# A change to a kernel

A Trainium2 kernel in raw Bass. Each change is traced through the code before it is run; then its result is given, and at the end why.

## The inputs

From the reference program:

~~~python
kernel_name = 'mk_seq_postln_d1_jaxref_r8_9f8425'
~~~

The reference program's inputs, by name, type and shape:

~~~text
L0_attn_hidden_states: float32 [8, 512, 128]
L0_attn_Wq: float32 [128, 512]
L0_attn_Wk: float32 [128, 64]
L0_attn_Wv: float32 [128, 64]
L0_attn_Wo: float32 [256, 128]
L0_ffn_wqkv: float32 [2, 128, 1536]
L0_ffn_q_scale: float32 [2, 64]
L0_ffn_k_scale: float32 [2, 64]
L0_ffn_wo: float32 [2, 512, 128]
L0_ffn_ln_g: float32 [2, 128]
L0_ffn_ln_b: float32 [2, 128]
L0_ffn_w1: float32 [2, 128, 682]
L0_ffn_b1: float32 [2, 682]
L0_ffn_w2: float32 [2, 341, 128]
L0_ffn_b2: float32 [2, 128]
~~~

## The kernel

This version passes the check below. Parts that the changes do not touch are left out, as marked.

~~~python
from contextlib import ExitStack
import concourse.bass as bass
from concourse import mybir
ALU = mybir.AluOpType
ACT = mybir.ActivationFunctionType
F32 = mybir.dt.float32
F32R = mybir.dt.float32r
BF16 = mybir.dt.bfloat16
I32 = mybir.dt.int32
AX_X = mybir.AxisListType.X
P = 128
B, S, C = 8, 512, 128
TT = S // P
LN_EPS = 1e-5
H, KV, D = 8, 2, 32
G = H // KV
NQK = (H + KV) * D
NQKV = NQK + KV * D
RD = D // 4
SPLIT = 3 * D
SM_SCALE = float(D) ** -0.5
LAYERS, LH, LD, W = 2, 8, 64, 64
INNER = LH * LD
PAIRS = LH // 2
# ... lines 25 to 28 left out
HT = (HID + P - 1) // P
HSIZE = [min(P, HID - P * i) for i in range(HT)]
B1A, B1G, LNG, LNB, B2, NCOLS = 0, HT, 2 * HT, 2 * HT + 1, 2 * HT + 2, 2 * HT + 3
XW = S + 2
class Signal:
    def __init__(self, sem, per, lead=1, unit=1):
        self.sem, self.per, self.lead, self.unit = sem, per, lead, unit
    def at(self, n, k):
        return n * (self.per * self.unit) + (self.lead * self.per + k) * self.unit
    def past(self, n, k, back=1):
        return n * (self.per * self.unit) + ((self.lead - back) * self.per + k) * self.unit
class Chain:
    def __init__(self, engine, sig, n, passed=None):
        self.engine, self.sig, self.n, self.count, self.passed = engine, sig, n, 0, passed
    def add(self, instruction):
        self.count += 1
        instruction.then_inc(self.sig.sem, 1)
    def settle(self):
        self.engine.wait_ge(self.sig.sem, self.sig.at(self.n, self.count))
    def settle_apart(self):
        self.settle()
        self.engine.sem_inc(self.passed, 1)
    def __call__(self, instruction):
        self.add(instruction)
        self.settle()
def rsqrt_steps(dve, link, out, x, tmp, least):
    half, y, z = tmp
    link(dve.tensor_scalar(half, x, least, None, ALU.max))
    link(dve.tensor_scalar(y.bitcast(I32), half.bitcast(I32), 1, None, ALU.logical_shift_right))
    link(dve.tensor_scalar(z.bitcast(I32), y.bitcast(I32), -1.0, 1597463007.0, ALU.mult, ALU.add))
    link(dve.tensor_scalar(half, half, -0.5, None, ALU.mult))
    src = z
    for i in range(3):
        a, b = (y, out)
        link(dve.tensor_tensor(a, src, src, ALU.mult))
        link(dve.tensor_tensor(a, a, half, ALU.mult))
        dst = out if i == 2 else z
        link(dve.scalar_tensor_tensor(out=dst, in0=a, scalar=1.5, in1=src, op0=ALU.add, op1=ALU.mult))
        src = dst
RSQRT_LINKS = 13
def layernorm_steps(dve, link, src, out, stats, mv, rstd, tmp):
    for t in range(TT):
        link.add(dve.bn_stats(stats[:, t, :], src[:, t, :]))
    link.settle_apart()
    for t in range(TT):
        link.add(dve.bn_aggr(mv[:, t, :], stats[:, t, :]))
    link.settle()
    link(dve.tensor_scalar(rstd[:, 0, :], mv[:, :, 1], LN_EPS, None, ALU.add))
    rsqrt_steps(dve, link, rstd[:, 1, :], rstd[:, 0, :], tmp, 1e-30)
    for t in range(TT):
        link.add(dve.tensor_scalar(out[:, t, :], src[:, t, :], mv[:, t, 0:1], rstd[:, 1, t:t + 1],
                                   ALU.subtract, ALU.mult))
    link.settle_apart()
LAYERNORM_LINKS = 3 * TT + 1 + RSQRT_LINKS
def global_attention_block(nc, io, xtok, xs, ident):
    with ExitStack() as ctx:
        def sb(name, shape, dt=F32):
            return ctx.enter_context(nc.sbuf_tensor(name, shape, dt))
        signals = []
        def signal(name, per, lead=1, unit=1):
            s = Signal(ctx.enter_context(nc.semaphore(name)), per, lead, unit)
# ... lines 90 to 114 stand in the diff
        stats = sb("a_stats", [P, TT, 6])
        mv = sb("a_mv", [P, TT, 2])
        rstd = sb("a_rstd", [P, 2, TT])
        small = [sb(f"a_small{i}", [P, TT])[:] for i in range(3)]
        consts_in = ctx.enter_context(nc.semaphore("consts_in"))
        xtok_in = ctx.enter_context(nc.semaphore("xtok_in"))
# ... lines 121 to 138 stand in the diff
        mrow_ready = signal("mrow_ready", H)
# ... lines 140 to 370 stand in the diff
            return ctx.enter_context(nc.sbuf_tensor(name, shape, dt))
        signals = []
        def signal(name, per, lead=1, unit=1):
            s = Signal(ctx.enter_context(nc.semaphore(name)), per, lead, unit)
            signals.append(s)
            return s
        ps = ctx.enter_context(nc.psum_tensor("ps_b", [P, 8, 512], F32))
        wqkv = sb("b_wqkv", [P, 3 * INNER])
        wo = sb("b_wo", [P, PAIRS, C])
        w1 = sb("c_w1", [P, 2 * HID])
        w2 = sb("c_w2", [P, HT, C])
        cols = sb("c_cols", [P, NCOLS])
        qs = sb("b_qs", [P, 2, LD])
        xpos = sb("b_xpos", [P, TT, 2, 2, LD])
        tab = sb("b_tab", [P, TT, 2, 2, LD])
        mask = sb("b_mask", [P, 2, KW])
        maskb = sb("b_maskb", [P, 2, KW], BF16)
        identb = sb("b_identb", [P, P], BF16)
        hT = sb("b_hT", [P, S])
        qk = sb("b_qk", [P, TT, 2, INNER])
        rot = sb("b_rot", [P, TT, 2, INNER])
        v = sb("b_v", [P, TT + 1, INNER])
        sq = sb("b_sq", [P, 2, INNER])
        ss = sb("b_ss", [P, TT, 2, LH])
        rn = sb("b_rn", [P, TT, 2, LH])
        small = [sb(f"b_small{i}", [P, TT * 2 * LH])[:] for i in range(3)]
        qT = sb("b_qT", [P, PAIRS, S])
        kT = sb("b_kT", [P, PAIRS, W + S])
        NPB = 2
        NU = 2 * LH
        nmax = sb("b_nmax", [P, NU, 2])
        bias = sb("b_bias", [P, NU, 2])
        probs = sb("b_probs", [P, NPB, 2, 2 * P])
        den = sb("b_den", [P, NU, 2])
        rden = sb("b_rden", [P, NU, 2])
        pT = sb("b_pT", [P, NPB, 2, 2, P])
        oT = sb("b_oT", [P, PAIRS, S])
        hc = sb("c_hT", [P, S])
        hn = sb("c_hn", [P, TT, C])
        hg = sb("c_hg", [P, S])
        gelu = sb("c_gelu", [P, HT, S])
        mid = sb("c_mid", [P, HT, S])
# ... lines 413 to 417 left out
        consts_in = ctx.enter_context(nc.semaphore("b_consts_in"))
        consts_set = ctx.enter_context(nc.semaphore("b_consts_set"))
        passed = ctx.enter_context(nc.semaphore("b_passed"))
# ... lines 421 to 432 left out
        turned = signal("b_turned", 2 * PAIRS)
        turned_act = signal("b_turned_act", PAIRS)
        turned_dve = signal("b_turned_dve", PAIRS)
        s_done = signal("b_s_done", NU)
        max_ready = signal("b_max_ready", NU)
        bias_ready = signal("b_bias_ready", NU)
        exp_ready = signal("b_exp_ready", 2 * NU)
# ... lines 440 to 443 left out
        pv_done = signal("b_pv_done", NU)
        oT_ready = signal("b_oT_ready", PAIRS)
        wo_done = signal("b_wo_done", 1)
# ... lines 447 to 463 left out
        def _(sp):
            for s in signals:
                sp.sem_inc(s.sem, s.lead * s.per * s.unit)
            sp.dma_start(xpos[:], io["xpos"].rearrange("(t p) a b d -> p t a b d", p=P)).then_inc(consts_in, 16)
            sp.dma_start(mask[:], io["mask"]).then_inc(consts_in, 16)
            with sp.Fori(0, LAYERS) as l:
                n_end = l * B - 1
                sp.wait_ge(wo_done.sem, wo_done.at(n_end, 1))
                sp.wait_ge(tab_ready.sem, tab_ready.past(l, 6))
                sp.dma_start(wqkv[:], io["wqkv"][l]).then_inc(bw_loaded.sem, 16)
                sp.dma_start(wo[:], io["lwo"][l].rearrange("(a p) c -> p a c", p=P)).then_inc(bw_loaded.sem, 16)
                sp.dma_start(qs[:, 0, :], io["qs"][bass.ds(l, 1), :].to_broadcast([P, LD])).then_inc(bw_loaded.sem, 16)
                sp.dma_start(qs[:, 1, :], io["ks"][bass.ds(l, 1), :].to_broadcast([P, LD])).then_inc(bw_loaded.sem, 16)
                sp.wait_ge(x_out.sem, x_out.past(n_end, 2, 0))
                sp.dma_start(w1[:], io["w1"][l]).then_inc(cw_loaded.sem, 16)
                sp.dma_start(w2[:, 0:2, :], io["w2"][l, 0:2 * P].rearrange("(a p) c -> p a c", p=P)).then_inc(cw_loaded.sem, 16)
                sp.dma_start(w2[0:HSIZE[2], 2, :], io["w2"][l, 2 * P:HID]).then_inc(cw_loaded.sem, 16)
                sp.dma_start(cols[:], io["cols"][l]).then_inc(cw_loaded.sem, 16)
            out = io["out"].rearrange("b (t p) c -> b p t c", p=P)
            with sp.Fori(0, B) as n:
                sp.wait_ge(f_link.sem, f_link.at(n, f_link.per))
                sp.dma_start(out[n], hn[:]).then_inc(f_stored.sem, 16)
            sp.wait_ge(f_stored.sem, f_stored.at(B - 1, 1))
        @block.gpsimd
        def _(pool):
            pool.memset(v[:, 0, :], 0.0).then_inc(consts_set, 1)
            pool.memset(kT[:, :, 0:W], 0.0).then_inc(consts_set, 1)
            pool.memset(probs[:], 0.0).then_inc(consts_set, 1)
            pool.wait_ge(consts_in, 32)
            pool.tensor_copy(maskb[:], mask[:]).then_inc(consts_cast, 1)
            pool.tensor_copy(identb[:], ident[:]).then_inc(consts_cast, 1)
            with pool.Fori(0, LAYERS) as l:
                pool.wait_ge(bw_loaded.sem, bw_loaded.at(l, BW))
                pool.wait_ge(rot_link.sem, rot_link.at(l * B - 1, rot_link.per))
                hd = LD // 2
                for j in range(2):
                    s = qs[:, j:j + 1, :].to_broadcast([P, TT, LD])
                    pool.tensor_tensor(tab[:, :, j, 0, :], xpos[:, :, j, 0, :], s, ALU.mult).then_inc(tab_ready.sem, 1)
                    pool.tensor_tensor(tab[:, :, j, 1, 0:hd], xpos[:, :, j, 1, 0:hd], s[:, :, hd:LD], ALU.mult).then_inc(tab_ready.sem, 1)
                    pool.tensor_tensor(tab[:, :, j, 1, hd:LD], xpos[:, :, j, 1, hd:LD], s[:, :, 0:hd], ALU.mult).then_inc(tab_ready.sem, 1)
# ... lines 504 to 514 left out
        def _(pe):
# ... lines 516 to 519 left out
            def project(n):
                pe.wait_ge(h_ready.sem, h_ready.at(n, 1))
                for t in range(TT):
                    for j in range(3):
                        i = 3 * t + j
                        if i >= 4:
                            pe.wait_ge(proj_copied.sem, proj_copied.at(n, i - 3))
                            k = i - 4
                            if k % 3 < 2:
                                pe.wait_ge(sq_ready.sem, sq_ready.at(n, 2 * (k // 3) + k % 3 + 1))
                        elif i == 0:
                            pe.wait_ge(x_added.sem, x_added.past(n, 2))
                            pe.wait_ge(exp_ready.sem, exp_ready.past(n, 2 * NU))
                        pe.matmul(ps[:, i % 4, :], hT[:, t * P:(t + 1) * P], wqkv[:, j * INNER:(j + 1) * INNER],
                                  start=True, stop=True).then_inc(proj_done.sem, 1)
            def turn(n):
                for i in range(2 * PAIRS):
                    j, a = 1 - i // PAIRS, i % PAIRS
                    if i == 0:
                        pe.wait_ge(rot_link.sem, rot_link.at(n, rot_link.per))
                        pe.wait_ge(proj_copied.sem, proj_copied.at(n, 3 * TT))
                    if i == PAIRS:
                        pass
                    if i >= 4:
                        if i % 2:
                            pe.wait_ge(turned_dve.sem, turned_dve.at(n, (i - 4) // 2 + 1))
                        else:
                            pe.wait_ge(turned_act.sem, turned_act.at(n, (i - 4) // 2 + 1))
                    for t in range(TT):
                        last = pe.transpose(ps[:, i % 4, t * P:(t + 1) * P], qk[:, t, j, a * P:(a + 1) * P], ident[:])
                    last.then_inc(turned.sem, 1)
            def scores(n, u):
                h, tt = u // 2, 2 * (u % 2)
                a, r = h // 2, 64 * (h % 2)
                if u == 0:
                    pe.wait_ge(turned_act.sem, turned_act.at(n, PAIRS))
                    pe.wait_ge(turned_dve.sem, turned_dve.at(n, PAIRS))
                if u >= 2:
                    pe.wait_ge(exp_ready.sem, exp_ready.at(n, 2 * (u - 2) + 2))
                for k in range(2):
                    t = tt + k
                    out = ps[:, s_bank(u), k * KW:(k + 1) * KW]
                    pe.matmul(out, qT[r:r + LD, a, t * P:(t + 1) * P], kT[r:r + LD, a, t * P:t * P + KW],
                              start=True, stop=False)
                    last = pe.matmul(out, identb[:], maskb[:, 0 if t == 0 else 1, :], start=False, stop=True)
                last.then_inc(s_done.sem, 1)
            def turn_probs(n, u):
# ... lines 567 to 569 left out
                for k in range(2):
                    for m in range(2):
                        last = pe.transpose(ps[:, 2 + u % 2, (2 * k + m) * P:(2 * k + m + 1) * P],
                                            probs[:, u % NPB, k, m * P:(m + 1) * P], ident[:])
                last.then_inc(p_turned.sem, 1)
            def weighted(n, u):
                h, tt = u // 2, 2 * (u % 2)
                a, r = h // 2, 64 * (h % 2)
                pe.wait_ge(pT_ready.sem, pT_ready.at(n, u + 1))
                if u % 4 == 0:
                    if a >= 2:
                        pe.wait_ge(oT_ready.sem, oT_ready.at(n, a - 1))
                    else:
                        pe.wait_ge(oT_ready.sem, oT_ready.past(n, PAIRS))
                for k in range(2):
                    t = tt + k
                    out = ps[r:r + LD, 4 + a % 2, t * P:(t + 1) * P]
                    pe.matmul(out, v[:, t + 1, h * LD:(h + 1) * LD], pT[:, u % NPB, k, 1, :], start=True, stop=False)
                    last = pe.matmul(out, v[64:P, t, h * LD:(h + 1) * LD], pT[64:P, u % NPB, k, 0, :],
                                     start=False, stop=True)
                last.then_inc(pv_done.sem, 1)
            def out_project(n):
                pe.wait_ge(oT_ready.sem, oT_ready.at(n, PAIRS))
                pe.wait_ge(x_added.sem, x_added.past(n, 2))
                for a in range(PAIRS):
                    last = pe.matmul(ps[:, 6, :], wo[:, a, :], oT[:, a, :], start=(a == 0), stop=(a == PAIRS - 1))
                last.then_inc(wo_done.sem, 1)
            def feed_forward(n):
# ... lines 598 to 600 left out
                for t in range(TT):
                    last = pe.transpose(ps[:, 0, t * P:(t + 1) * P], hc[:, t * P:(t + 1) * P], ident[:])
                last.then_inc(hc_turned.sem, 1)
                pe.wait_ge(ln_link.sem, ln_link.at(n, ln_link.per))
                for t in range(TT):
                    last = pe.transpose(ps[:, 0, t * P:(t + 1) * P], hn[:, t, :], ident[:])
                last.then_inc(hn_turned.sem, 1)
                pe.wait_ge(hg_ready.sem, hg_ready.at(n, 1))
                for i in range(HT):
                    m = HSIZE[i]
                    for a in (1, 0):
                        bank = 1 + 2 * i + a
# ... lines 613 to 615 left out
                for i in range(HT):
# ... lines 617 to 620 left out
                    last = pe.matmul(ps[:, 7, :], w2[0:m, i, :], mid[0:m, i, :], start=(i == 0), stop=(i == HT - 1))
# ... lines 622 to 646 left out
            with pe.Fori(0, B) as n:
                pe.wait_ge(f_copied.sem, f_copied.at(n, 2))
                pe.wait_ge(f_link.sem, f_link.past(n, f_link.per))
                for t in range(TT):
                    last = pe.transpose(ps[:, 0, t * P:(t + 1) * P], hc[:, t * P:(t + 1) * P], ident[:])
# ... lines 652 to 723 left out
        def _(dve):
# ... lines 725 to 727 left out
            with dve.Fori(0, LAYERS) as l:
                dve.wait_ge(tab_ready.sem, tab_ready.at(l, 6))
                dve.sem_inc(passed, 1)
                with dve.Fori(0, B) as b:
# ... lines 732 to 745 left out
                    for j in range(2):
                        x = qk[:, :, j, :].rearrange("p t (h d) -> p t h d", d=LD)
                        r = rot[:, :, j, :].rearrange("p t (h d) -> p t h d", d=LD)
                        cos = tab[:, :, j, 0:1, :].to_broadcast([P, TT, LH, LD])
# ... lines 750 to 818 left out
        ident = ctx.enter_context(nc.sbuf_tensor("ident_sb", [P, P], F32))
        xtok = ctx.enter_context(nc.sbuf_tensor("xtok", [P, B * TT, C], F32))
        xs = ctx.enter_context(nc.sbuf_tensor("xs", [P, B, XW], F32))
# ... lines 822 to 829 left out
    rope = np.stack([np.concatenate([c, c], 1), np.concatenate([-s, s], 1)], 1).astype(f)
    half = np.arange(0, LD, 2, dtype=f)
# ... lines 832 to 836 left out
    scale = (base[None, :] ** power[:, None]).astype(f)
    c, s = np.cos(fr), np.sin(fr)
    two = lambda a, b: np.concatenate([a, b], 1)
# ... lines 840 to 843 left out
    seen = (j <= i) & (j >= i - W)
# ... lines 845 to 856 left out
    cols = np.zeros((LAYERS, P, NCOLS), np.float32)
# ... lines 858 to 861 left out
    for at, name in ((LNG, "L0_ffn_ln_g"), (LNB, "L0_ffn_ln_b"), (B2, "L0_ffn_b2")):
# ... lines 863 to 866 left out
    io = {k: nc.dram_tensor("in_" + k, a.shape, mybir.dt.from_np(a.dtype), kind="ExternalInput").ap()
          for k, a in arrays.items()}
# ... lines 869 to 872 left out
~~~

## The check

Each version is built for the chip and then run in the instruction-level simulator with its race detector on. The run must end, and the outputs must be finite and agree with the reference within bounds. A version can fail by a data race, a semaphore race, a deadlock, NaN or inf, wrong values, a read of memory that it has not written, or a refusal by the build. The simulator fills memory that was never written with NaN and refuses most reads of bytes that still belong to an earlier tile. The race detector takes semaphore waits and drains, with what follows from them, as order. Queue order serves between TensorE's matmuls and transposes, except in the row-tile case below; on another engine it does not order a compute instruction's write after an earlier compute instruction's read, whatever the distance. It also counts as data races, when nothing orders them, two engines on one PSUM bank and 32-partition quadrant, reads included; two matmuls from different row tiles of one tiling mode into one bank and quadrant; and two Pool instructions in which different Q7 cores both read or both write the same 16 partitions, the cores being counted from each operand's start partition. A wait on an engine's compute instruction covers its earlier compute instructions. Most reads of SBUF or PSUM bytes last written under another tensor's name are refused, padding included.

## Change 1, to the kernel above

~~~diff
--- before.py
+++ after.py
@@ -90,25 +90,46 @@
             signals.append(s)
             return s
         ps = ctx.enter_context(nc.psum_tensor("ps_a", [P, 8, 512], F32))
-        S_BANK, ST_BANK, GATE_BANKS, O_BANK, DEN_BANK, MISC = 0, 2, (4, 7), 5, 6, 7
-        NST = 3
+        S_BANK, ST_BANK, HEAD_BANK, O_BANK, DEN_BANK, TAIL_BANK = 0, 2, 4, 5, 6, 7
+        NST = 2
+        NH = H + KV
+        HEAD = [("xT", 0)] + [("qkv", t) for t in range(TT)] + [("gate", g) for g in range(KV)]
+        HEAD += [("turn", H + g) for g in range(KV)] + [("turn", h) for h in range(H)]
+        NP = len(HEAD)
+        PIECE = {piece: k for k, piece in enumerate(HEAD)}
+        FIRST_TURN = PIECE["turn", H]
+        SLOTS = {
+            0: [(0, ("turn", 6)), None, (0, ("turn", 7))],
+            1: [(1, ("xT", 0)), (1, ("qkv", 0)), (1, ("qkv", 1))],
+            2: [(1, ("qkv", 2)), (1, ("qkv", 3)), None],
+            3: [(1, ("gate", 0)), None, None],
+            4: [(1, ("gate", 1)), None, None],
+            5: [(1, ("turn", H)), (1, ("turn", H + 1)), (1, ("turn", 0))],
+            6: [(1, ("turn", 1)), (1, ("turn", 2)), (1, ("turn", 3))],
+            7: [(1, ("turn", 4)), (1, ("turn", 5)), None],
+        }
+        WEIGHTED = {5: (0, 0, [0]), 6: (0, 0, [1]), 7: (0, 0, [2]), 0: (1, 0, [3]),
+                    1: (1, 1, [0, 1]), 2: (1, 1, [2]), 3: (1, 1, [3])}
+        OUT_COPY = {0: 0, 3: 1}
         wqkv = sb("a_wqkv", [P, NQKV])
         wgate = sb("a_wgate", [P, H * D])
         wo = sb("a_wo", [P, KV, C])
         rope = sb("a_rope", [P, TT, 2, RD])
         ones32 = sb("a_ones32", [P, D])
         xstage = sb("a_xstage", [P, TT, C])
-        xT = sb("a_xT", [P, S])
-        qkv = sb("a_qkv", [P, TT, NQKV])
-        rot = sb("a_rot", [P, 2, TT, H + KV, RD])
-        q3 = sb("a_q3", [P, TT, H + KV, SPLIT])
+        xT = [sb(f"a_xT{p}", [P, S]) for p in range(2)]
+        qkv = [sb(f"a_qkv{p}", [P, TT, NQKV]) for p in range(2)]
+        rot = sb("a_rot", [P, 2, TT, NH, RD])
+        q3 = sb("a_q3", [P, TT, NH, SPLIT])
         qT = sb("a_qT", [P, H, S], F32R)
-        kT = sb("a_kT", [P, KV, S], F32R)
-        onesrow = sb("a_onesrow", [1, KV, S])
+        kT = [sb(f"a_kT{p}", [P, KV, S], F32R) for p in range(2)]
+        v = sb("a_v", [P, KV, TT, D])
         nmax = sb("a_nmax", [P, H, TT])
         probs = sb("a_probs", [P, KV, G, TT, S])
-        gate = sb("a_gate", [P, KV, S])
-        tanh = sb("a_tanh", [P, KV, S])
+        gate = [sb(f"a_gate{p}", [P, KV, S]) for p in range(2)]
+        tanh = sb("a_tanh", [P, S])
+        outs = sb("a_outs", [P, S])
+        dens = sb("a_dens", [P, S])
         rden = sb("a_rden", [P, S])
         og = sb("a_og", [P, KV, S])
         y = sb("a_y", [P, TT, C])
@@ -121,18 +142,11 @@
         consts_set = ctx.enter_context(nc.semaphore("consts_set"))
         passed = ctx.enter_context(nc.semaphore("passed"))
         x_loaded = signal("x_loaded", 1, unit=16)
-        xT_done = signal("xT_done", 1)
-        xT_ready = signal("xT_ready", 1)
-        qkv_done = signal("qkv_done", TT)
-        qkv_ready = signal("qkv_ready", TT)
-        gate_done = signal("gate_done", KV)
-        tanh_ready = signal("tanh_ready", KV)
+        head_done = signal("head_done", NP)
+        head_read = signal("head_read", NP)
         gate_ready = signal("gate_ready", KV)
-        NH = H + KV
-        split_link = signal("split_link", 9)
-        turned = signal("turned", NH)
-        turned_act = signal("turned_act", NH // 2)
-        turned_dve = signal("turned_dve", NH // 2)
+        split_link = signal("split_link", 7)
+        dup_ready = signal("dup_ready", 2)
         s_done = signal("s_done", 2 * H)
         max_ready = signal("max_ready", 2 * H)
         mrow_done = signal("mrow_done", H)
@@ -140,231 +154,349 @@
         st_done = signal("st_done", H * TT)
         exp_ready = signal("exp_ready", H * TT)
         pv_done = signal("pv_done", KV * TT)
-        og_link = signal("og_link", 3 * KV)
+        outs_ready = signal("outs_ready", 2 * KV)
+        rden_link = signal("rden_link", 3 * KV, lead=2)
+        v_ready = signal("v_ready", KV, lead=2)
+        og_ready = signal("og_ready", KV)
         wo_done = signal("wo_done", 1)
-        norm_link = signal("norm_link", 1 + LAYERNORM_LINKS)
+        norm_link = signal("norm_link", 2 + LAYERNORM_LINKS)
         xn_turned = signal("xn_turned", 1)
         xs_ready = signal("xs_ready", 2)
+        def over_batches(engine, head, batch, drain):
+            head(0, 0)
+            batch(0, 0, cur=True, nxt=True, prev=False)
+            with engine.Fori(0, (B - 2) // 2) as m:
+                for i in range(2):
+                    batch(m * 2 + (i + 1), 1 - i, cur=True, nxt=True, prev=True)
+            batch(B - 1, 1, cur=True, nxt=False, prev=True)
+            drain(B, 0, cur=False, nxt=False, prev=True)
+        def before(n, p, j, cur, prev):
+            return (n, p, j - 1, cur) if j else (n - 1, 1 - p, H - 1, prev)
+        def slot_piece(n, p, j, slot, cur, nxt):
+            if SLOTS[j][slot] is None:
+                return None
+            ahead, piece = SLOTS[j][slot]
+            if not (nxt if ahead else cur):
+                return None
+            return n + ahead, (p + ahead) % 2, piece
+        def first_pieces():
+            return [x for x in HEAD if x not in (("turn", 6), ("turn", 7))]
         block = ctx.enter_context(nc.Block())
         @block.sync
         def _(sp):
             for s in signals:
                 sp.sem_inc(s.sem, s.lead * s.per * s.unit)
             x_dram = io["x"].rearrange("b (t p) c -> b p t c", p=P)
+            sp.dma_start(xstage[:], x_dram[0]).then_inc(x_loaded.sem, 16)
             sp.dma_start(ident[:], io["ident"]).then_inc(consts_in, 16)
             sp.dma_start(wqkv[:, 0:H * D], io["wq"][:, 0:H * D]).then_inc(consts_in, 16)
             sp.dma_start(wqkv[:, H * D:NQK], io["wk"]).then_inc(consts_in, 16)
             sp.dma_start(wqkv[:, NQK:NQKV], io["wv"]).then_inc(consts_in, 16)
             sp.dma_start(wgate[:], io["wq"][:, H * D:2 * H * D]).then_inc(consts_in, 16)
+            sp.dma_start(rope[:], io["rope"].rearrange("(t p) a r -> p t a r", p=P)).then_inc(consts_in, 16)
             sp.dma_start(wo[:], io["wo"].rearrange("(g p) c -> p g c", p=P)).then_inc(consts_in, 16)
-            sp.dma_start(rope[:], io["rope"].rearrange("(t p) a r -> p t a r", p=P)).then_inc(consts_in, 16)
             sp.dma_start(xtok[:], io["x"].rearrange("b (t p) c -> p (b t) c", p=P)).then_inc(xtok_in, 16)
-            with sp.Fori(0, B) as n:
-                sp.wait_ge(xT_done.sem, xT_done.past(n, 1))
-                sp.dma_start(xstage[:], x_dram[n]).then_inc(x_loaded.sem, 16)
+            with sp.Fori(0, B - 1) as m:
+                sp.wait_ge(head_done.sem, head_done.at(m, 1))
+                sp.dma_start(xstage[:], x_dram[m + 1]).then_inc(x_loaded.sem, 16)
         CONSTS = 7 * 16
-        TURN_ORDER = [H, H + 1] + list(range(H))
-        def turned_target(h):
-            return kT[0:SPLIT, h - H, :] if h >= H else qT[0:SPLIT, h, :]
+        SETS = 4
         @block.gpsimd
         def _(pool):
             pool.memset(ones32[:], 1.0).then_inc(consts_set, 1)
-            pool.memset(onesrow[:], 1.0).then_inc(consts_set, 1)
+            for p in range(2):
+                pool.wait_ge(consts_set, p + 1)
+                pool.memset(kT[p][SPLIT:SPLIT + 1, :, :].bitcast(F32), 1.0).then_inc(consts_set, 1)
+            pool.wait_ge(consts_set, SETS - 1)
             pool.memset(xs[:], 0.0).then_inc(consts_set, 1)
-        SETS = 3
-        def products(pe, out, lhsT, rhs):
-            return pe.matmul(out, lhsT, rhs, start=True, stop=True)
+            def duplicate(n):
+                pool.wait_ge(split_link.sem, split_link.at(n, 5))
+                pool.sem_inc(passed, 1)
+                pool.tensor_copy(q3[:, :, 0:H, D:2 * D], q3[:, :, 0:H, 0:D]).then_inc(dup_ready.sem, 1)
+                pool.tensor_copy(q3[:, :, H:NH, 2 * D:], q3[:, :, H:NH, 0:D]).then_inc(dup_ready.sem, 1)
+            def gated(n, g):
+                pool.wait_ge(rden_link.sem, rden_link.at(n, 3 * g + 3))
+                pool.wait_ge(wo_done.sem, wo_done.past(n, 1))
+                pool.tensor_tensor(og[:, g, :], outs[:], rden[:], ALU.mult).then_inc(og_ready.sem, 1)
+            def keep_v(n, p, g):
+                pool.wait_ge(pv_done.sem, pv_done.past(n, (g + 1) * TT))
+                pool.wait_ge(head_read.sem, head_read.at(n, PIECE["qkv", TT - 1] + 1))
+                pool.sem_inc(passed, 1)
+                pool.tensor_copy(v[:, g], qkv[p][:, :, NQK + g * D:NQK + (g + 1) * D]).then_inc(v_ready.sem, 1)
+            def batch(n, p, cur, nxt, prev):
+                if prev:
+                    gated(n - 1, 0)
+                if cur:
+                    keep_v(n, p, 0)
+                if nxt:
+                    duplicate(n + 1)
+                if prev:
+                    gated(n - 1, 1)
+                if cur:
+                    keep_v(n, p, 1)
+            over_batches(pool, lambda n, p: duplicate(n), batch, batch)
         @block.tensor
         def _(pe):
             pe.wait_ge(consts_in, CONSTS)
             pe.wait_ge(consts_set, SETS)
-            def project(n):
-                pe.wait_ge(x_loaded.sem, x_loaded.at(n, 1))
-                pe.wait_ge(xs_ready.sem, xs_ready.past(n, 2))
-                for t in range(TT):
-                    last = pe.transpose(ps[:, MISC, t * P:(t + 1) * P], xstage[:, t, :], ident[:])
-                last.then_inc(xT_done.sem, 1)
-                pe.wait_ge(xT_ready.sem, xT_ready.at(n, 1))
-                pe.wait_ge(exp_ready.sem, exp_ready.past(n, H * TT))
-                pe.wait_ge(max_ready.sem, max_ready.past(n, 2 * H))
-                for t in range(TT):
-                    products(pe, ps[:, t, 0:NQKV], xT[:, t * P:(t + 1) * P], wqkv[:]).then_inc(qkv_done.sem, 1)
-                for g in range(KV):
-                    products(pe, ps[:, GATE_BANKS[g], :], wgate[:, g * P:(g + 1) * P], xT[:]).then_inc(gate_done.sem, 1)
-            def turn(n):
-                pe.wait_ge(split_link.sem, split_link.at(n, split_link.per))
-                for i, h in enumerate(TURN_ORDER):
-                    if i < 4:
-                        pe.wait_ge(qkv_ready.sem, qkv_ready.at(n, i + 1))
-                    elif i % 2:
-                        pe.wait_ge(turned_dve.sem, turned_dve.at(n, (i - 4) // 2 + 1))
-                    else:
-                        pe.wait_ge(turned_act.sem, turned_act.at(n, (i - 4) // 2 + 1))
+            def piece(n, p, name):
+                kind, i = name
+                k = PIECE[name]
+                bank = ps[:, HEAD_BANK, :]
+                if k:
+                    pe.wait_ge(head_read.sem, head_read.at(n, k))
+                    if HEAD[k - 1][0] == "gate":
+                        pe.wait_ge(gate_ready.sem, gate_ready.at(n, HEAD[k - 1][1] + 1))
+                else:
+                    pe.wait_ge(head_read.sem, head_read.past(n, NP))
+                if kind == "xT":
+                    pe.wait_ge(x_loaded.sem, x_loaded.at(n, 1))
                     for t in range(TT):
-                        last = pe.transpose(ps[0:SPLIT, i % 4, t * P:(t + 1) * P], q3[:, t, h, :], ident[:])
-                    last.then_inc(turned.sem, 1)
-            def scores(n, h, half):
+                        last = pe.transpose(bank[:, t * P:(t + 1) * P], xstage[:, t, :], ident[:])
+                elif kind == "qkv":
+                    last = pe.matmul(bank[:, 0:NQKV], xT[p][:, i * P:(i + 1) * P], wqkv[:], start=True, stop=True)
+                elif kind == "gate":
+                    last = pe.matmul(bank, wgate[:, i * P:(i + 1) * P], xT[p][:], start=True, stop=True)
+                else:
+                    if k == FIRST_TURN:
+                        pe.wait_ge(split_link.sem, split_link.at(n, split_link.per))
+                        pe.wait_ge(dup_ready.sem, dup_ready.at(n, 2))
+                    for t in range(TT):
+                        last = pe.transpose(ps[0:SPLIT, HEAD_BANK, t * P:(t + 1) * P], q3[:, t, i, :], ident[:])
+                last.then_inc(head_done.sem, 1)
+            def scores(n, p, h, half):
                 if h == 0 and half == 0:
-                    pe.wait_ge(turned_act.sem, turned_act.at(n, NH // 2))
-                    pe.wait_ge(turned_dve.sem, turned_dve.at(n, NH // 2))
+                    pe.wait_ge(head_read.sem, head_read.at(n, PIECE["turn", 5] + 1))
+                    pe.wait_ge(max_ready.sem, max_ready.past(n, 2 * H))
                 else:
                     pe.wait_ge(max_ready.sem, max_ready.at(n, 2 * h + half))
+                if h >= 6 and half == 0:
+                    pe.wait_ge(head_read.sem, head_read.at(n, PIECE["turn", h] + 1))
                 for t in range(2):
                     q = (2 * half + t) * P
-                    last = pe.matmul(ps[:, S_BANK + t, :], qT[0:SPLIT, h, q:q + P], kT[0:SPLIT, h // G, :],
+                    last = pe.matmul(ps[:, S_BANK + t, :], qT[0:SPLIT, h, q:q + P], kT[p][0:SPLIT, h // G, :],
                                      start=True, stop=True)
                 last.then_inc(s_done.sem, 1)
             def max_row(n, h):
                 pe.wait_ge(max_ready.sem, max_ready.at(n, 2 * h + 2))
-                if h == 0:
-                    pe.wait_ge(gate_ready.sem, gate_ready.at(n, KV))
-                else:
-                    pe.wait_ge(mrow_ready.sem, mrow_ready.at(n, h))
+                pe.wait_ge(mrow_ready.sem, mrow_ready.at(n, h))
+                if h == 5:
+                    pe.wait_ge(norm_link.sem, norm_link.past(n, 1))
+                if h == 7:
+                    pe.wait_ge(xs_ready.sem, xs_ready.past(n, 2))
                 for t in range(TT):
-                    last = pe.transpose(ps[0:1, MISC, t * P:(t + 1) * P], nmax[:, h, t:t + 1], ident[:])
+                    last = pe.transpose(ps[0:1, TAIL_BANK, t * P:(t + 1) * P], nmax[:, h, t:t + 1], ident[:])
                 last.then_inc(mrow_done.sem, 1)
-            def scores_t(n, h, tiles):
+            def scores_t(n, p, h, tiles):
                 if tiles[0] == 0:
                     pe.wait_ge(mrow_ready.sem, mrow_ready.at(n, h + 1))
                 for t in tiles:
                     i = h * TT + t
-                    if i >= NST:
-                        pe.wait_ge(exp_ready.sem, exp_ready.at(n, i - NST + 1))
-                    elif i == 2:
-                        pe.wait_ge(gate_ready.sem, gate_ready.at(n, 1))
-                    pe.matmul(ps[:, ST_BANK + i % NST, :], kT[0:SPLIT + 1, h // G, t * P:(t + 1) * P],
+                    pe.wait_ge(exp_ready.sem, exp_ready.at(n, i - NST + 1))
+                    pe.matmul(ps[:, ST_BANK + i % NST, :], kT[p][0:SPLIT + 1, h // G, t * P:(t + 1) * P],
                               qT[0:SPLIT + 1, h, :], start=True, stop=True).then_inc(st_done.sem, 1)
-            def weighted(n, g, t):
+            def weighted(n, p, g, t):
                 if t == 0:
                     pe.wait_ge(exp_ready.sem, exp_ready.at(n, (g + 1) * G * TT))
-                    if g == 0:
-                        pe.wait_ge(og_link.sem, og_link.past(n, 3 * KV))
-                    else:
-                        pe.wait_ge(og_link.sem, og_link.at(n, 3))
+                    pe.wait_ge(outs_ready.sem, outs_ready.at(n, 2 * g))
+                    pe.wait_ge(v_ready.sem, v_ready.at(n, g + 1))
                 for j in range(G):
-                    pe.matmul(ps[D * j:D * (j + 1), O_BANK, :], qkv[:, t, NQK + g * D:NQK + (g + 1) * D],
+                    pe.matmul(ps[D * j:D * (j + 1), O_BANK, :], v[:, g, t, :],
                               probs[:, g, j, t, :], start=(t == 0), stop=(t == TT - 1))
                 for j in range(G):
                     last = pe.matmul(ps[D * j:D * (j + 1), DEN_BANK, :], ones32[:],
                                      probs[:, g, j, t, :], start=(t == 0), stop=(t == TT - 1))
                 last.then_inc(pv_done.sem, 1)
             def out_project(n):
-                pe.wait_ge(og_link.sem, og_link.at(n, 3 * KV))
+                pe.wait_ge(og_ready.sem, og_ready.at(n, KV))
+                pe.wait_ge(mrow_ready.sem, mrow_ready.at(n + 1, 5) if n_has_next(n) else mrow_ready.at(n, H))
                 for t in range(TT):
                     for g in range(KV):
-                        last = pe.matmul(ps[:, MISC, t * C:(t + 1) * C], og[:, g, t * P:(t + 1) * P], wo[:, g, :],
+                        last = pe.matmul(ps[:, TAIL_BANK, t * C:(t + 1) * C], og[:, g, t * P:(t + 1) * P], wo[:, g, :],
                                          start=(g == 0), stop=(g == KV - 1))
                 last.then_inc(wo_done.sem, 1)
-                pe.wait_ge(norm_link.sem, norm_link.at(n, norm_link.per))
+            def n_has_next(n):
+                return not (isinstance(n, int) and n == B - 1)
+            def turn_result(n):
+                pe.wait_ge(norm_link.sem, norm_link.at(n, norm_link.per - 1))
+                pe.wait_ge(mrow_ready.sem, mrow_ready.at(n + 1, 7) if n_has_next(n) else mrow_ready.at(n, H))
                 for t in range(TT):
-                    last = pe.transpose(ps[:, MISC, t * P:(t + 1) * P], y[:, t, :], ident[:])
+                    last = pe.transpose(ps[:, TAIL_BANK, t * P:(t + 1) * P], y[:, t, :], ident[:])
                 last.then_inc(xn_turned.sem, 1)
-            with pe.Fori(0, B) as n:
-                project(n)
-                turn(n)
-                for h in range(H + 1):
-                    if h < H:
-                        scores(n, h, 0)
-                    if h >= 1:
-                        max_row(n, h - 1)
-                    for t in {5: [0], 6: [1], 7: [2, 3]}.get(h, []):
-                        weighted(n, 0, t)
-                    if h >= 1:
-                        scores_t(n, h - 1, [0, 1])
-                    if h < H:
-                        scores(n, h, 1)
-                    if h >= 1:
-                        scores_t(n, h - 1, [2, 3])
-                for t in range(TT):
-                    weighted(n, 1, t)
-                out_project(n)
+            def batch(n, p, cur, nxt, prev):
+                for j in range(H):
+                    bn, bp, bh, has_before = before(n, p, j, cur, prev)
+                    def slot(i):
+                        if x := slot_piece(n, p, j, i, cur, nxt):
+                            piece(*x)
+                    if cur:
+                        scores(n, p, j, 0)
+                    if has_before:
+                        max_row(bn, bh)
+                    slot(0)
+                    if j in WEIGHTED:
+                        back, g, tiles = WEIGHTED[j]
+                        if prev if back else cur:
+                            for t in tiles:
+                                weighted(n - back, (p + back) % 2, g, t)
+                    if has_before:
+                        scores_t(bn, bp, bh, [0, 1])
+                    if cur:
+                        scores(n, p, j, 1)
+                    slot(1)
+                    if has_before:
+                        scores_t(bn, bp, bh, [2, 3])
+                    slot(2)
+                    if j == 5 and prev:
+                        out_project(n - 1)
+                    if j == 7 and prev:
+                        turn_result(n - 1)
+            def head(n, p):
+                for name in first_pieces():
+                    piece(n, p, name)
+            over_batches(pe, head, batch, batch)
         @block.scalar
         def _(act):
+            def read_piece(n, p, name):
+                kind, i = name
+                k = PIECE[name]
+                act.wait_ge(head_done.sem, head_done.at(n, k + 1))
+                bank = ps[:, HEAD_BANK, :]
+                if kind == "xT":
+                    out = act.copy(xT[p][:], bank)
+                elif kind == "qkv":
+                    act.wait_ge(v_ready.sem, v_ready.past(n, KV, 2))
+                    out = act.copy(qkv[p][:, i, :], bank[:, 0:NQKV])
+                elif kind == "gate":
+                    act.wait_ge(gate_ready.sem, gate_ready.at(n, i))
+                    out = act.activation(tanh[:], bank, ACT.Tanh, scale=0.5)
+                elif i >= H:
+                    out = act.copy(kT[p][0:SPLIT, i - H, :], ps[0:SPLIT, HEAD_BANK, :])
+                else:
+                    act.wait_ge(st_done.sem, st_done.past(n, (i + 1) * TT))
+                    out = act.copy(qT[0:SPLIT, i, :], ps[0:SPLIT, HEAD_BANK, :])
+                out.then_inc(head_read.sem, 1)
+            def exponentials(n, h, tiles):
+                for t in tiles:
+                    i = h * TT + t
+                    act.wait_ge(st_done.sem, st_done.at(n, i + 1))
+                    if h % G == 0 and t == 0:
+                        act.wait_ge(pv_done.sem, pv_done.past(n, (h // G + 1) * TT))
+                    act.activation(probs[:, h // G, h % G, t, :], ps[:, ST_BANK + i % NST, :], ACT.Exp,
+                                   scale=SM_SCALE).then_inc(exp_ready.sem, 1)
+            def batch(n, p, cur, nxt, prev):
+                for j in range(H):
+                    bn, bp, bh, has_before = before(n, p, j, cur, prev)
+                    def slot(i):
+                        if x := slot_piece(n, p, j, i, cur, nxt):
+                            read_piece(*x)
+                    if has_before:
+                        act.wait_ge(mrow_done.sem, mrow_done.at(bn, bh + 1))
+                        act.copy(qT[SPLIT:SPLIT + 1, bh, :], ps[0:1, TAIL_BANK, :]).then_inc(mrow_ready.sem, 1)
+                    slot(0)
+                    if j in OUT_COPY and prev:
+                        g = OUT_COPY[j]
+                        act.wait_ge(pv_done.sem, pv_done.at(n - 1, (g + 1) * TT))
+                        act.wait_ge(og_ready.sem, og_ready.at(n - 1, g))
+                        act.copy(outs[:], ps[:, O_BANK, :]).then_inc(outs_ready.sem, 1)
+                        act.copy(dens[:], ps[:, DEN_BANK, :]).then_inc(outs_ready.sem, 1)
+                    if has_before:
+                        exponentials(bn, bh, [0, 1])
+                    slot(1)
+                    if has_before:
+                        exponentials(bn, bh, [2, 3])
+                    slot(2)
+                    if j == 7 and prev:
+                        act.wait_ge(xn_turned.sem, xn_turned.at(n - 1, 1))
+                        act.copy(xs[0:64, n - 1, 0:S], ps[0:64, TAIL_BANK, :]).then_inc(xs_ready.sem, 1)
+                        act.copy(xs[64:P, n - 1, 1:S + 1], ps[64:P, TAIL_BANK, :]).then_inc(xs_ready.sem, 1)
+            def head(n, p):
+                for name in first_pieces():
+                    read_piece(n, p, name)
             act.wait_ge(consts_set, SETS)
-            act.copy(kT[SPLIT:SPLIT + 1, :, :], onesrow[:]).then_inc(consts_set, 1)
-            with act.Fori(0, B) as n:
-                act.wait_ge(xT_done.sem, xT_done.at(n, 1))
-                act.wait_ge(gate_done.sem, gate_done.past(n, KV))
-                act.copy(xT[:], ps[:, MISC, :]).then_inc(xT_ready.sem, 1)
-                for t in range(TT):
-                    act.wait_ge(qkv_done.sem, qkv_done.at(n, t + 1))
-                    if t == 0:
-                        act.wait_ge(pv_done.sem, pv_done.past(n, KV * TT))
-                        act.wait_ge(split_link.sem, split_link.past(n, split_link.per))
-                    act.copy(qkv[:, t, :], ps[:, t, 0:NQKV]).then_inc(qkv_ready.sem, 1)
-                for g in range(KV):
-                    act.wait_ge(gate_done.sem, gate_done.at(n, g + 1))
-                    act.wait_ge(gate_ready.sem, gate_ready.past(n, g + 1))
-                    act.activation(tanh[:, g, :], ps[:, GATE_BANKS[g], :], ACT.Tanh, scale=0.5).then_inc(tanh_ready.sem, 1)
-                for i in range(0, NH, 2):
-                    act.wait_ge(turned.sem, turned.at(n, i + 1))
-                    act.copy(turned_target(TURN_ORDER[i]), ps[0:SPLIT, i % 4, :]).then_inc(turned_act.sem, 1)
-                for h in range(H):
-                    act.wait_ge(mrow_done.sem, mrow_done.at(n, h + 1))
-                    act.copy(qT[SPLIT:SPLIT + 1, h, :], ps[0:1, MISC, :]).then_inc(mrow_ready.sem, 1)
-                    for t in range(TT):
-                        i = h * TT + t
-                        act.wait_ge(st_done.sem, st_done.at(n, i + 1))
-                        if h % G == 0 and t == 0:
-                            act.wait_ge(pv_done.sem, pv_done.past(n, (h // G + 1) * TT))
-                        act.activation(probs[:, h // G, h % G, t, :], ps[:, ST_BANK + i % NST, :], ACT.Exp,
-                                       scale=SM_SCALE).then_inc(exp_ready.sem, 1)
-                act.wait_ge(xn_turned.sem, xn_turned.at(n, 1))
-                act.copy(xs[0:64, n, 0:S], ps[0:64, MISC, :]).then_inc(xs_ready.sem, 1)
-                act.copy(xs[64:P, n, 1:S + 1], ps[64:P, MISC, :]).then_inc(xs_ready.sem, 1)
+            over_batches(act, head, batch, batch)
         @block.vector
         def _(dve):
             dve.wait_ge(consts_in, CONSTS)
             dve.wait_ge(xtok_in, 16)
-            dve.wait_ge(consts_set, SETS + 1)
-            with dve.Fori(0, B) as n:
-                split, outs, norm = (Chain(dve, sig, n, passed) for sig in (split_link, og_link, norm_link))
-                dve.wait_ge(qkv_ready.sem, qkv_ready.at(n, TT))
-                heads = qkv[:, :, 0:NQK].rearrange("p t (h d) -> p t h d", d=D)
+            dve.wait_ge(consts_set, SETS)
+            def maxima(n, h, half):
+                dve.wait_ge(s_done.sem, s_done.at(n, 2 * h + half + 1))
+                if half == 0:
+                    dve.wait_ge(mrow_done.sem, mrow_done.past(n, h + 1))
+                dve.tensor_reduce(nmax[:, h, 2 * half:2 * half + 2], ps[:, S_BANK:S_BANK + 2, :], AX_X,
+                                  ALU.max, negate=True).then_inc(max_ready.sem, 1)
+            def rotate(n, p, split):
+                dve.wait_ge(head_read.sem, head_read.at(n, PIECE["qkv", TT - 1] + 1))
+                heads = qkv[p][:, :, 0:NQK].rearrange("p t (h d) -> p t h d", d=D)
                 cos = rope[:, :, 0:1, :].to_broadcast([P, TT, NH, RD])
                 sin = rope[:, :, 1:2, :].to_broadcast([P, TT, NH, RD])
                 hr = RD // 2
-                split(dve.tensor_tensor(rot[:, 0], heads[:, :, :, 0:RD], cos, ALU.mult))
-                split(dve.tensor_tensor(rot[:, 1, :, :, 0:hr], heads[:, :, :, hr:RD], sin[:, :, :, 0:hr], ALU.mult))
+                split.add(dve.tensor_tensor(rot[:, 0], heads[:, :, :, 0:RD], cos, ALU.mult))
+                split.add(dve.tensor_tensor(rot[:, 1, :, :, 0:hr], heads[:, :, :, hr:RD], sin[:, :, :, 0:hr], ALU.mult))
                 split(dve.tensor_tensor(rot[:, 1, :, :, hr:RD], heads[:, :, :, 0:hr], sin[:, :, :, hr:RD], ALU.mult))
                 split(dve.tensor_tensor(heads[:, :, :, 0:RD], rot[:, 0], rot[:, 1], ALU.add))
-                dve.wait_ge(turned.sem, turned.past(n, NH))
-                hi = q3[:, :, :, 0:D]
-                split(dve.tensor_copy(hi.bitcast(F32R), heads))
-                split(dve.tensor_copy(q3[:, :, 0:H, D:2 * D], q3[:, :, 0:H, 0:D]))
-                split(dve.tensor_tensor(q3[:, :, 0:H, 2 * D:].bitcast(F32R), heads[:, :, 0:H, :], q3[:, :, 0:H, 0:D], ALU.subtract))
-                split(dve.tensor_copy(q3[:, :, H:NH, 2 * D:], q3[:, :, H:NH, 0:D]))
-                split(dve.tensor_tensor(q3[:, :, H:NH, D:2 * D].bitcast(F32R), heads[:, :, H:NH, :], q3[:, :, H:NH, 0:D], ALU.subtract))
-                for g in range(KV):
-                    dve.wait_ge(tanh_ready.sem, tanh_ready.at(n, g + 1))
-                    dve.wait_ge(og_link.sem, og_link.past(n, 3 * KV))
-                    dve.scalar_tensor_tensor(out=gate[:, g, :], in0=tanh[:, g, :], scalar=1.0,
-                                             in1=ps[:, GATE_BANKS[g], :], op0=ALU.add,
-                                             op1=ALU.mult).then_inc(gate_ready.sem, 1)
-                for i in range(1, NH, 2):
-                    dve.wait_ge(turned.sem, turned.at(n, i + 1))
-                    dve.tensor_copy(turned_target(TURN_ORDER[i]), ps[0:SPLIT, i % 4, :]).then_inc(turned_dve.sem, 1)
-                for h in range(H):
-                    for half in range(2):
-                        dve.wait_ge(s_done.sem, s_done.at(n, 2 * h + half + 1))
-                        if h == 0 and half == 0:
-                            dve.wait_ge(mrow_done.sem, mrow_done.past(n, H))
-                        dve.tensor_reduce(nmax[:, h, 2 * half:2 * half + 2], ps[:, S_BANK:S_BANK + 2, :], AX_X,
-                                          ALU.max, negate=True).then_inc(max_ready.sem, 1)
-                for g in range(KV):
-                    dve.wait_ge(pv_done.sem, pv_done.at(n, (g + 1) * TT))
-                    outs(dve.reciprocal(rden[:], ps[:, DEN_BANK, :]))
-                    outs(dve.tensor_tensor(rden[:], rden[:], gate[:, g, :], ALU.mult))
-                    if g == 0:
-                        dve.wait_ge(wo_done.sem, wo_done.past(n, 1))
-                    outs(dve.scalar_tensor_tensor(out=og[:, g, :], in0=ps[:, O_BANK, :], scalar=0.5, in1=rden[:],
-                                                  op0=ALU.mult, op1=ALU.mult))
+            def split_parts(n, p, split):
+                heads = qkv[p][:, :, 0:NQK].rearrange("p t (h d) -> p t h d", d=D)
+                dve.wait_ge(head_done.sem, head_done.past(n, NP))
+                split(dve.tensor_copy(q3[:, :, :, 0:D].bitcast(F32R), heads))
+                split.add(dve.tensor_tensor(q3[:, :, 0:H, 2 * D:].bitcast(F32R), heads[:, :, 0:H, :],
+                                            q3[:, :, 0:H, 0:D], ALU.subtract))
+                split.add(dve.tensor_tensor(q3[:, :, H:NH, D:2 * D].bitcast(F32R), heads[:, :, H:NH, :],
+                                            q3[:, :, H:NH, 0:D], ALU.subtract))
+            def silu(n, p, g):
+                dve.wait_ge(head_read.sem, head_read.at(n, PIECE["gate", g] + 1))
+                dve.wait_ge(rden_link.sem, rden_link.past(n, 3 * g + 3, 2))
+                dve.scalar_tensor_tensor(out=gate[p][:, g, :], in0=tanh[:], scalar=1.0,
+                                         in1=ps[:, HEAD_BANK, :], op0=ALU.add, op1=ALU.mult).then_inc(gate_ready.sem, 1)
+            def reciprocals(n, chain, g, half):
+                cols = slice(half * S // 2, (half + 1) * S // 2)
+                if half == 0:
+                    dve.wait_ge(outs_ready.sem, outs_ready.at(n, 2 * g + 2))
+                    dve.wait_ge(og_ready.sem, og_ready.at(n, g))
+                chain.add(dve.reciprocal(rden[:, cols], dens[:, cols]))
+            def gates(n, p, chain, g):
+                chain.settle()
+                chain.add(dve.scalar_tensor_tensor(out=rden[:], in0=rden[:], scalar=0.5, in1=gate[p][:, g, :],
+                                                   op0=ALU.mult, op1=ALU.mult))
+            def residual(n, norm):
                 dve.wait_ge(wo_done.sem, wo_done.at(n, 1))
                 dve.wait_ge(xn_turned.sem, xn_turned.past(n, 1))
-                x_n = xtok[:, bass.ds(n * TT, TT), :]
-                norm(dve.tensor_tensor(y[:], ps[:, MISC, :].rearrange("p (t c) -> p t c", c=C), x_n, ALU.add))
+                dve.wait_ge(norm_link.sem, norm_link.past(n, norm_link.per))
+                norm(dve.tensor_tensor(y[:], ps[:, TAIL_BANK, :].rearrange("p (t c) -> p t c", c=C),
+                                       xtok[:, bass.ds(n * TT, TT), :], ALU.add))
                 layernorm_steps(dve, norm, y, y, stats, mv, rstd, small)
-                dve.tensor_copy(x_n, y[:])
+                norm.add(dve.tensor_copy(xtok[:, bass.ds(n * TT, TT), :], y[:]))
+            def batch(n, p, cur, nxt, prev):
+                split = Chain(dve, split_link, n + 1, passed)
+                rden_chain = Chain(dve, rden_link, n - 1, passed)
+                norm = Chain(dve, norm_link, n - 1, passed)
+                for j in range(H):
+                    if cur:
+                        maxima(n, j, 0)
+                    if j in (1, 4) and prev:
+                        reciprocals(n - 1, rden_chain, (j - 1) // 3, 0)
+                    if j == 3 and nxt:
+                        rotate(n + 1, 1 - p, split)
+                    if cur:
+                        maxima(n, j, 1)
+                    if j in (1, 4) and prev:
+                        reciprocals(n - 1, rden_chain, (j - 1) // 3, 1)
+                        gates(n - 1, 1 - p, rden_chain, (j - 1) // 3)
+                    if j == 3 and nxt:
+                        silu(n + 1, 1 - p, 0)
+                        split_parts(n + 1, 1 - p, split)
+                    if j == 4 and nxt:
+                        silu(n + 1, 1 - p, 1)
+                    if j == 5 and prev:
+                        residual(n - 1, norm)
+            def head(n, p):
+                split = Chain(dve, split_link, n, passed)
+                rotate(n, p, split)
+                split_parts(n, p, split)
+                for g in range(KV):
+                    silu(n, p, g)
+            over_batches(dve, head, batch, batch)
 def ffn_block(nc, io, xtok, xs, ident):
     with ExitStack() as ctx:
         def sb(name, shape, dt=F32):
~~~

### Trace

1. Hunks in diff order:
 - Buffers: `xT`, `qkv`, `kT`, `gate` become pairs. `v`, `outs`, `dens` are new; `tanh` shrinks; `onesrow` goes. PSUM: S 0-1, ST 2-3, HEAD 4, O 5, DEN 6, TAIL 7. New tables `HEAD`, `SLOTS`, `WEIGHTED`, `OUT_COPY`.
 - Signals: `head_done`, `head_read` (17 each), `split_link` 7, `dup_ready`, `outs_ready` 4, `rden_link` 6 and `v_ready` 2 (both lead 2), `og_ready`, `norm_link` 28.
 - SP: the first `xstage` load moves out of the loop.
 - Pool: memsets of `kT[p]` row 96, `duplicate`, `gated`, `keep_v`.
 - PE, ACT, DVE: batch n is pipelined with the head of n+1 and the tail of n-1.

2. Loop cover. `head(0,0)`, `batch(0,0)`, then m=0..2 gives n=1..6 with p=1,0,…, then `batch(7,1)`, then the drain with n=8, p=0. Parity is n%2 throughout. `first_pieces()` leaves out turns 6 and 7, and slot j=0 of batch 0 issues them. HEAD order is xT, qkv 0-3, gate 0-1, turns 8, 9, 0..7: 17 pieces, and SLOTS follow that order from j=1 to the next j=0.

3. Chain counts. `rotate` has 4 links and `split_parts` 3: 7. `rden_link` has 2 reciprocals + 1 per g: 6. Norm: 1 + (4+4+1+13+4) + 1 = 28; `turn_result` waits for 27, the value after the last normalisation has settled.

4. Constants. Pool increments `consts_set` to 1, waits 1, kT[0] gives 2, waits 2, kT[1] gives 3, waits `SETS - 1` = 3, and `xs` gives 4. PE, ACT and DVE wait for 4. A memset starting at partition 96 maps to different Q7 cores than one starting at 0, and these waits separate them. The row is written under the name kT, as 1.0, before any read. Could the F32 bitcast be refused as the source of an F32R matmul operand? The value 1.0 needs no rounding. The Trainium skill does not state a producer rule, so some build risk stays open.

5. HEAD_BANK. Each PE piece waits `head_read.at(n, k)`, and piece 0 waits `past(n, NP)`. A gate is read by ACT and then DVE; `silu` waits for `head_read` and the following piece also waits for `gate_ready.at(n, i+1)`. `tanh` is rewritten only after `gate_ready.at(n, i)`. No two engines meet in bank 4.

6. `qkv[p]` reuse by n and n+2. ACT waits `v_ready.past(n, KV, 2)`, meaning both Pool copies of n-2; with lead 2 the value for n=0 is 2 against an initial 4. DVE's unsettled links 6 and 7 also read it. PE's first turn of n-2 waited `split_link` 7, and ACT waits a later `head_done`, so they are covered. DVE's in-place write touches columns 0:320 and Pool reads 320:384.

7. `q3`. Link 5 waits `head_done.past(n, NP)`, so the old turns are finished. Pool starts at link 5, writing q columns 32:64 and k columns 64:96, while DVE writes q 64:96 and k 32:64: disjoint. PE waits for both `split_link` 7 and `dup_ready` 2. DVE's next write of 0:32 follows turns that waited for every reader.

8. Single `qT`. Turn 0 of n+1 is at j=5 of batch n, and ACT waits `st_done.past(n+1, 4)`, met by `scores_t(n,0)` at j=1. Turn 5 at j=7 needs 24, from j=6. Turn 7 at the next j=0 sits in slot 2, after `scores_t(n,7,[2,3])` and after ACT's exponentials. `scores` of h=6 and 7 wait for their own turns. `kT[p]` is overwritten at j=5, after the last `scores_t` of n-1 at j=0 in PE order, and ACT's wait on `head_done` covers it.

9. ST banks. i=0 waits `exp_ready.at(n, -1)`, i.e. the 31st exponential of n-1, which frees bank 2. `probs` group 0 waits `pv_done.at(n-1, 4)` from j=0, and group 1 waits for 8 from j=3; its writes come at j=5.

10. Output path. ACT copies O and DEN after `pv_done` 4 or 8 and `og_ready.at(n-1, g)`, so the last readers of `outs` and `dens` are done: Pool's multiply waited on the DVE chain. PE waits `outs_ready.at(n, 2g)` before restarting banks 5 and 6. DVE rewrites `rden` after `og_ready.at(n, g)`. The two halves cover columns 0:256 and 256:512, and `gates` settles first. `outs` reaches Pool through `outs_ready` and then `rden_link`.

11. `gate[p]`. `silu(n+1, ·, g)` waits `rden_link.at(n-1, 3g+3)`. For n+1=1 that is 9 and 12, both met by the initial 12. At j=4 `gates` for g=1 is issued before `silu` 1, so there is no cycle.

12. `v`. `keep_v(n, p, 0)` waits `pv_done.at(n-1, 4)`, while `weighted(n,·,0,0)` at j=5 waits `v_ready` 1. g=1 waits for 8, reached at j=3, and is needed at the next j=1.

13. TAIL_BANK. Could `out_project(n-1)` overwrite a row of maxima? At j=5 five rows are issued and it waits `mrow_ready.at(n, 5)`. Row 5 at j=6 waits `norm_link.past(n, 1)`, DVE's only read of the bank. `turn_result` at j=7 waits for 7 rows and norm 27, and row 7 at the next j=0 waits for `xs_ready` 2. In the drain n-1=7 is an int equal to B-1, so both wait `mrow_ready.at(7, 8)`.

14. DVE write after read in the tail. `residual` waits `xn_turned.past` for PE's reads of `y` and `norm_link.past(n, 28)` for DVE's own copy. The `xtok` copy follows a settle. `nmax` waits `mrow_done.past(n, h+1)`.

15. Cycles over engines, middle batch.
 - j=3: ACT needs `weighted` g1 tile 3, which PE issues before `scores_t`. DVE `rotate` needs qkv 3, read at j=2.
 - j=4: PE's gate 1 needs `silu` 0, after `maxima(3,1)`, whose scores are already issued.
 - j=5: the first turn needs `silu` 1 and Pool's `duplicate`, which follows `gated(n-1,0)` and `keep_v(n,0)`, both ready. `out_project` needs `gated(n-1,1)`, fed by DVE at j=4.
 - j=7: ACT's `xn_turned` needs DVE's residual, placed after `maxima(5,1)`.
 - Drain: only tail items remain, each with its producer.
 No cycle is found. The first head also runs, since `split_parts` and `silu` wait only for pieces PE can issue.

16. `xstage`. SP reloads m+1 after `head_done.at(m, 1)`, seven reloads, never two in flight. Signal increments precede the first DMA on SP.

17. Legality and space. Pool touches only SBUF; each DVE instruction has at most one PSUM input. O and DEN outputs start at 0/32/64/96 with full K, in one row tile. Block total, with the shared tensors, is about 188,000 bytes against roughly 208 KiB usable.

18. Values. `gate` = (tanh+1)·x, `rden` = 0.5·gate/den, `og` = outs·rden, the same product as before. The hi/hi/lo and hi/lo/hi layouts are kept.

19. Weighing: no ordering fault is found. The riskiest new access is ACT's write of single-buffered `qT` for n+1 during batch n, closed by `act.wait_ge(st_done.sem, st_done.past(n, (i + 1) * TT))`. What remains is the build's view of the F32 memset in an F32R tensor. The forecast is a pass.

Verdict before the run: it passes the check (chance of passing: 80 in 100).

### Result

The version passed the check.

## Why change 1 passed

A near version failed with a data race:

~~~text
RaceCondition: Serialization hazard (Pool instruction with Q7 core 6 writing SBUF partitions 96-111 then Pool instruction with Q7 core 0 writing SBUF partitions 96-111): the earlier instruction is Pool instruction #5 and engine Pool is only synchronized with Pool instructions through #4 when the current instruction issues; two Q7 cores both reading, or both writing, the same 16 SBUF partitions at the same time can corrupt data and hang the Pool engine (seen on trn2 hardware). Make the Pool engine wait for the earlier instruction's completion before it issues the current one.
Earlier instruction:
[cut]
~~~

From that version to this one (the hunks that bear on the fault; 8 others are left out):

~~~diff
--- before.py
+++ after.py
@@ -204,5 +206,7 @@
             pool.memset(ones32[:], 1.0).then_inc(consts_set, 1)
             for p in range(2):
+                pool.wait_ge(consts_set, p + 1)
                 pool.memset(kT[p][SPLIT:SPLIT + 1, :, :].bitcast(F32), 1.0).then_inc(consts_set, 1)
+            pool.wait_ge(consts_set, SETS - 1)
             pool.memset(xs[:], 0.0).then_inc(consts_set, 1)
             def duplicate(n):
~~~

The place most easily broken is Pool's start-up. `pool.memset(ones32[:], 1.0)` starts at partition 0, so Q7 core 6 writes partitions 96-111. `kT[p][SPLIT:SPLIT + 1, :, :]` starts at partition 96, where core 0 writes. `xs` starts at 0 again. The deciding rule comes from the message: two cores must not write the same 16 partitions at the same time, even in different tensors, without a wait that covers the earlier instruction's completion or an explicit drain. The Trainium skill's GPSIMD page agrees that consecutive Pool instructions are no barrier between cores.

The near version issued these memsets with no waits. Its message has core 6 writing and then core 0 writing 96-111. The listing is cut and the pair is not named, but `ones32` is the only memset issued before the `kT` ones, so it is the earlier instruction, and the later one is a `kT` memset, most likely that of `kT[0]`.

Here `pool.wait_ge(consts_set, p + 1)` asks for 1 before `kT[0]`, and only `ones32` can supply it. `pool.wait_ge(consts_set, SETS - 1)` asks for 3 before `xs`, so both `kT` memsets are complete; that boundary has the reverse core pair (its failure alone not run). The wait for 2 separates two memsets that both use core 0. The later Pool operands in this block all start at partition 0.

The other differences, such as `v` and `rden_link` with `lead=2`, are not tied to that message.

On a chip. No chip run of this version is shown, and a pass in the simulator leaves that open.

The trace in hindsight. The forecast was right. Step 4 decided it: it counted `consts_set` through 1, 2, 3 and 4 and stated that a memset starting at partition 96 uses different Q7 cores from one starting at 0. Recounted: 17 pieces, 7 split links, 28 norm links, thresholds 9 and 12 against an initial 12, and 187,664 bytes for "about 188,000". The result settles step 4's open doubt about the F32 memset in an F32R tensor, as far as build and simulator go. Step 19 named the `qT` write as the riskiest access, while the near run failed at the memsets that step 4 had already closed. No step rested on a left-out line.

To carry over. When a Pool memset on a partition slice is placed between Pool memsets that start at partition 0, map the Q7 cores from each operand's start partition and check for a wait on the earlier instruction at both boundaries, even when the tensors differ.
